# A change to a kernel

A Trainium2 kernel in Tile for eight cores. Each change is traced through the code before it is run; then its result is given, and at the end why.

## The inputs

From the reference program:

~~~python
kernel_name = 'mk_seq_preln_d1_jaxref_r2_2a0788'
~~~

The reference program's inputs, by name, type and shape, before any split over the cores:

~~~text
L0_attn_x: bfloat16 [4, 2048, 512]
L0_attn_Wq: bfloat16 [512, 1024]
L0_attn_Wk: bfloat16 [512, 1024]
L0_attn_Wv: bfloat16 [512, 1024]
L0_attn_Wo: bfloat16 [1024, 512]
L0_attn_Wa: bfloat16 [512, 16]
L0_attn_ba: bfloat16 [16]
L0_ffn_CB: bfloat16 [512, 512]
L0_ffn_SCB: bfloat16 [512]
L0_ffn_bias: bfloat16 [512]
~~~

## The kernel

This version passes the check below.

~~~python
from contextlib import ExitStack
import ml_dtypes
import numpy as np
from concourse import bass, mybir
from concourse.libnrt import PhysicalAddress, get_dma_mask_from_physical, logical_to_physical_core_id
BF = mybir.dt.bfloat16
F16 = mybir.dt.float16
F32 = mybir.dt.float32
AF = mybir.ActivationFunctionType
OP = mybir.AluOpType
ENG = mybir.EngineType
P = 128
D = 512
H = 16
NC = 8
BIG = 60000.0
GROUPS = [(c, c + 1) for c in range(NC)]
def input_shard_spec():
    return {"L0_attn_x": (("core_a", "core_b"), "hbm", None)}
def _peer(arm, r):
    lg = arm.logical - arm.logical % 8 + r
    ph = logical_to_physical_core_id(lg, arm.node_id_4, trn_type="TRN2")
    return ph, PhysicalAddress.from_phys(ph, node_id=arm.node_id_4)
def _popcount(m):
    return bin(m).count("1")
def _consts():
    t = np.arange(P)
    rh = np.zeros((96, H, P), np.float32)
    for b in range(H):
        rh[b, b, :] = -1
        rh[16 + b, b, :] = -1
    rh[32, :, :] = 1
    for m in range(1, 64):
        rh[32 + m, :, :] = ((t % 64) < m)[None, :]
    lh = np.zeros((64, 2, P), np.float32)
    lh[0, 0, 64:] = -BIG
    for m in range(1, 64):
        lh[m, 0, m] = -BIG
        lh[m, 1, 64 + m] = -BIG
    lh = np.repeat(lh[:, :, None, :], NC, axis=2)
    return rh.reshape(96, H * P).astype(np.float16), lh.reshape(64, 2 * NC * P).astype(np.float16)
def kernel(tc, ins, outs):
    nc = tc.nc
    x_d = ins["L0_attn_x"][0]
    out = outs[0].rearrange("b (h n) d -> (b h) n d", h=2)
    t_np = np.arange(P)
    every = nc.dram_tensor("gathered", [8, NC * P, D], BF)
    e_d = nc.dram_tensor("exp_l", [H, NC * P], BF)
    diag_d = nc.dram_tensor("diag_l", [NC, 2, H, H, P], F16)
    rh_n, lh_n = _consts()
    with ExitStack() as es:
        pool = lambda name, bufs=1, **k: es.enter_context(tc.sbuf_pool(name=name, bufs=bufs, **k))
        cst = pool("cst")
        keep = pool("keep")
        sm = pool("small", 4)
        work = pool("work", 2)
        ps = es.enter_context(tc.psum_pool(name="ps", bufs=1))
        mmt = lambda shape, dt=F32: ps.tile(shape, dt, name="mm", bufs=4)
        bigt = lambda: ps.tile([P, 2, 512], F32, name="big", bufs=2)
        nc.scalar.preload_act_table_set("natural_log_exp_and_others")
        xs = keep.tile([P, NC, D], BF, name="xs")
        xv = x_d.rearrange("(c p) d -> p c d", p=P)
        t8k = lambda shape: work.tile(shape, BF, name="t8k", bufs=6)
        t1k = lambda shape: work.tile(shape, BF, name="t1k", bufs=5)
        t4k = lambda shape, dt=BF: work.tile(shape, dt, name="t4k", bufs=9)
        wk = t8k([P, 4, 1024])
        wq = t8k([P, 4, 1024])
        wv = t8k([P, 4, 1024])
        cbf = t4k([P, 4, D])
        wview = {k: ins[k].rearrange("(o p) n -> p o n", p=P) for k in ("L0_attn_Wq", "L0_attn_Wk", "L0_attn_Wv", "L0_attn_Wo")}
        def wload(t, name, half):
            s = slice(half * 512, half * 512 + 512)
            nc.sync.dma_start(out=t[:, :, s], in_=wview[name][:, :, s])
        nc.sync.dma_start(out=xs[:, 0, :], in_=xv[:, 0, :])
        nc.sync.dma_start(out=xs[:, 1:3, :], in_=xv[:, 1:3, :])
        wload(wv, "L0_attn_Wv", 0)
        nc.sync.dma_start(out=xs[:, 3:5, :], in_=xv[:, 3:5, :])
        nc.sync.dma_start(out=xs[:, 5:8, :], in_=xv[:, 5:8, :])
        wload(wv, "L0_attn_Wv", 1)
        rh = [keep.tile([P, H, P], F16, name="rh%d" % k) for k in range(3)]
        for half in range(2):
            wload(wq, "L0_attn_Wq", half)
        for half in range(2):
            wload(wk, "L0_attn_Wk", half)
        scb = cst.tile([P, 4], BF, name="scb")
        nc.sync.dma_start(out=scb[:], in_=ins["L0_ffn_SCB"].rearrange("(o p) -> p o", p=P))
        nc.sync.dma_start(
            out=diag_d[:].rearrange("c k b e i -> (c k b) (e i)"),
            in_=nc.inline_tensor(np.zeros((1, H * P), np.float16), "c_zero")[0].partition_broadcast(2 * NC * H),
        )
        lh = keep.tile([P, 2, NC, P], F16, name="lh")
        nc.sync.dma_start(
            out=lh[64:128].rearrange("p a c j -> p (a c j)"), in_=nc.inline_tensor(lh_n, "c_lh")[:]
        )
        rh_c = nc.inline_tensor(rh_n, "c_rh")
        for k in range(3):
            nc.sync.dma_start(out=rh[k][32:128].rearrange("p h i -> p (h i)"), in_=rh_c[:])
        bias = cst.tile([P, D], BF, name="bias")
        nc.sync.dma_start(out=bias[:], in_=ins["L0_ffn_bias"][:].partition_broadcast(P))
        nc.sync.dma_start(out=cbf[:], in_=ins["L0_ffn_CB"].rearrange("(o p) k -> p o k", p=P))
        ident = cst.tile([P, P], BF, name="ident")
        nc.scalar.dma_start(out=ident[:], in_=nc.inline_tensor(np.eye(P, dtype=ml_dtypes.bfloat16), "c_ident")[:])
        wa = keep.tile([P, 4, H], BF, name="wa")
        nc.scalar.dma_start(out=wa[:], in_=ins["L0_attn_Wa"].rearrange("(o p) n -> p o n", p=P))
        ba2 = cst.tile([P, H], BF, name="ba2")
        nc.scalar.dma_start(out=ba2[:], in_=ins["L0_attn_ba"][:].partition_broadcast(P))
        tri = cst.tile([P, P], F16, name="tri")
        nc.scalar.dma_start(
            out=tri[:], in_=nc.inline_tensor((t_np[:, None] <= t_np[None, :]).astype(np.float16), "c_tri")[:]
        )
        ones = cst.tile([P, P], F16, name="ones")
        nc.gpsimd.memset(ones[:], 1.0)
        eps_ln = cst.tile([P, 1], F32, name="eps_ln")
        nc.gpsimd.memset(eps_ln[:], 1e-5)
        one_c = cst.tile([P, 1], F32, name="one_c")
        nc.gpsimd.memset(one_c[:], 1.0)
        gat = keep.tile([P, 7, D], BF, name="gat")
        sin = keep.tile([P, 8, 65], F32, name="sin")
        nc.gpsimd.memset(sin[:], 0.0)
        v1 = keep.tile([P, NC, H, 65], BF, name="v1")
        nc.gpsimd.memset(v1[:, :, :, 64:65], 1.0)
        sl = keep.tile([P, NC - 1, 8, 65], BF, name="sl")
        cc = es.enter_context(
            tc.collective(replica_groups=[list(range(8))], shared_outs=[sin[:], every[:], gat[:]], sems=1 + len(GROUPS))
        )
        xnt = keep.tile([P, 4, NC * P], BF, name="xnt")
        ktok, kpair = {}, [None]
        kt = keep.tile([P, 8, NC * P], BF, name="kt")
        cbt = keep.tile([P, 4, D], BF, name="cbt")
        w_all = keep.tile([P, NC, H], F32, name="w_all")
        dpair = keep.tile([P, NC, 8], F32, name="dpair")
        ppair = keep.tile([P, NC, 8], F32, name="ppair")
        fin = xs
        es.enter_context(tc.manual_schedule(engines={ENG.PE}))
        def layernorm(src, dst, tag):
            st = sm.tile([P, 6], F32, name="st_" + tag)
            nc.vector.bn_stats(st[:], src)
            mv = sm.tile([P, 2], F32, name="mv_" + tag)
            nc.vector.bn_aggr(mv[:], st[:])
            lv = sm.tile([P, 1], F32, name="lv_" + tag)
            nc.scalar.activation(lv[:], mv[:, 1:2], AF.Ln, bias=eps_ln[:])
            rs = sm.tile([P, 1], F32, name="rs_" + tag)
            nc.scalar.activation(rs[:], lv[:], AF.Exp, scale=-0.5)
            nc.vector.tensor_scalar(dst, src, mv[:, 0:1], rs[:], OP.subtract, OP.mult)
        last_dve = [None]
        def elu1(dst, src):
            e = t1k([P, D])
            nc.scalar.activation(e[:], src, AF.Exp)
            nc.vector.tensor_scalar(e[:], e[:], 1.0, None, OP.min)
            last_dve[0] = nc.vector.scalar_tensor_tensor(dst, src, 1.0, e[:], OP.add, OP.max)
        junk = mmt([P, D])
        for _ in range(40):
            nc.tensor.matmul(junk[:, 0:P], ones[:], ones[:], start=True, stop=True)
        gate = bigt()[:].rearrange("p a n -> p (a n)")
        xn_t = {}
        def stage_ln(c):
            xn_t[c] = t1k([P, D])
            layernorm(xs[:, c, :], xn_t[c][:], "a")
        def stage_t(c):
            tp = mmt([P, 4, P], BF)
            for o in range(4):
                nc.tensor.transpose(tp[:, o, :], xn_t[c][:, o * P : o * P + P], ident[:])
            nc.scalar.copy(xnt[:, :, c * P : c * P + P], tp[:])
        def stage_gate(c):
            for o in range(4):
                nc.tensor.matmul(
                    gate[:, c * H : c * H + H], xnt[:, o, c * P : c * P + P], wa[:, o, :], start=o == 0, stop=o == 3
                )
        def project(w, c, half):
            p = mmt([P, D])
            for o in range(4):
                nc.tensor.matmul(
                    p[:], xnt[:, o, c * P : c * P + P], w[:, o, half * 512 : half * 512 + 512], start=o == 0, stop=o == 3
                )
            return p
        def stage_k(c, half):
            p = project(wk, c, half)
            if half == 0:
                if c % 2 == 0:
                    kpair[0] = t4k([P, 2, 1024])
                ktok[c] = kpair[0][:, c % 2]
            elu1(ktok[c][:, half * 512 : half * 512 + 512], p[:])
        def stage_kt(c):
            tp = mmt([P, 8, P], BF)
            for p in range(8):
                nc.tensor.transpose(tp[:, p, :], ktok[c][:, p * P : p * P + P], ident[:])
            nc.scalar.copy(kt[:, :, c * P : c * P + P], tp[:])
        lh2 = keep.tile([P, 2, NC, H], F16, name="lh2")
        def stage_la():
            ba2f = cst.tile([P, H], F32, name="ba2f")
            nc.vector.tensor_scalar(ba2f[:], ba2[:], 2.0, None, OP.add)
            zb = work.tile([P, NC, H], F32, name="zb", bufs=1)
            nc.vector.tensor_tensor(
                zb[:], gate[:, 0:128].rearrange("p (c h) -> p c h", h=H),
                ba2f[:].unsqueeze(1).to_broadcast([P, NC, H]), OP.add,
            )
            za = work.tile([P, NC, H], F32, name="za", bufs=1)
            nc.scalar.activation(za[:], zb[:], AF.Abs)
            nc.scalar.activation(za[:], za[:], AF.Exp, scale=-1.0)
            nc.scalar.activation(za[:], za[:], AF.Ln, bias=one_c[:])
            la = work.tile([P, NC, H], F32, name="la", bufs=1)
            nc.vector.scalar_tensor_tensor(la[:], zb[:], 0.0, za[:], OP.min, OP.subtract)
            nc.vector.tensor_scalar(la[:], la[:], -87.0, None, OP.max)
            nc.vector.tensor_copy(lh2[:, 0], la[:])
            nc.vector.tensor_tensor(lh2[:, 1], la[:], lh2[:, 0], OP.subtract)
        def stage_lmm():
            lt = bigt()
            for c in range(NC):
                for part in range(2):
                    nc.tensor.matmul(
                        lt[0:16, c // 4, (c % 4) * P : (c % 4) * P + P], lh2[:, part, c, :], tri[:],
                        start=part == 0, stop=part == 1,
                    )
            ltv = lt[0:16].rearrange("p a n -> p (a n)")
            hl = t4k([H, 2, NC * P], F16)
            nc.vector.tensor_copy(hl[:, 0], ltv)
            nc.vector.tensor_tensor(hl[:, 1], ltv, hl[:, 0], OP.subtract)
            for part in range(2):
                nc.sync.dma_start(
                    out=bass.AP(
                        tensor=diag_d, offset=part * H * H * P,
                        ap=[[(H + 1) * P, H], [2 * H * H * P, NC], [1, P]],
                    ),
                    in_=hl[:, part].rearrange("p (c i) -> p c i", i=P),
                )
            for part in range(2):
                for a in range(2):
                    nc.sync.dma_start(
                        out=lh[32 + 16 * part : 48 + 16 * part, a],
                        in_=hl[:, part].rearrange("p (c i) -> p c i", i=P),
                    )
            for k, mat in ((1, tri), (2, ones)):
                for part in range(2):
                    nc.tensor.matmul(
                        gate[:, k * 128 : k * 128 + 128], mat[:], lh2[:, part], start=part == 0, stop=part == 1
                    )
            el = t4k([H, NC * P])
            nc.scalar.activation(el[:], ltv, AF.Exp)
            nc.sync.dma_start(out=e_d[:], in_=el[:])
            lsb = work.tile([P, NC, H], F32, name="zb", bufs=1)
            nc.vector.tensor_copy(lsb[:], gate[:, 128:256].rearrange("p (c h) -> p c h", h=H))
            tsb = work.tile([P, NC, H], F32, name="tsb", bufs=1)
            nc.vector.tensor_copy(tsb[:], gate[:, 256:384].rearrange("p (c h) -> p c h", h=H))
            nc.vector.tensor_tensor(w_all[:], tsb[:], lsb[:], OP.subtract)
            nc.scalar.activation(w_all[:], w_all[:], AF.Exp)
            cum = work.tile([P, NC, H], F32, name="cum", bufs=1)
            nc.gpsimd.memset(cum[:, 0, :], 0.0)
            for c in range(1, NC):
                nc.gpsimd.tensor_tensor(cum[:, c, :], cum[:, c - 1, :], tsb[:, c - 1, :], OP.add)
            for dst, src in ((dpair, tsb), (ppair, cum)):
                for par in range(2):
                    rows = slice(par * 64, par * 64 + 64)
                    nc.scalar.activation(
                        dst[rows], src[rows].rearrange("p c (i r) -> p c i r", r=2)[:, :, :, par], AF.Exp
                    )
        qt, qe, em = {}, {}, {}
        def stage_em(t2):
            em[t2] = t8k([P, 8, 512])
            ev = e_d[:].rearrange("(i r) n -> r i n", r=2)
            for par in range(2):
                nc.sync.dma_start(
                    out=em[t2][par * 64 : par * 64 + 64], in_=ev[par, :, t2 * 512 : t2 * 512 + 512].partition_broadcast(64)
                )
            qe[t2] = em[t2]
        def stage_q(t2, p):
            if p == 0:
                qt[t2] = t8k([P, 8, 512])
            pp = mmt([P, D])
            for o in range(4):
                nc.tensor.matmul(
                    pp[:], wq[:, o, p * P : p * P + P], xnt[:, o, t2 * 512 : t2 * 512 + 512], start=o == 0, stop=o == 3
                )
            elu1(qt[t2][:, p, :], pp[:])
        def stage_qe(t2, p):
            eng = nc.gpsimd if p % 2 else nc.vector
            eng.tensor_tensor(qe[t2][:, p, :], qt[t2][:, p, :], em[t2][:, p, :], OP.mult)
        dsb, at = {}, {}
        def stage_rh(c):
            nc.sync.dma_start(
                out=rh[c % 3][0:32].rearrange("p h i -> p (h i)"), in_=diag_d[c].rearrange("k b e i -> (k b) (e i)")
            )
        def stage_d(c, g):
            if g == 0:
                dsb[c] = t4k([P, 2, 2, 4, P])
            if True:
                for par in range(2):
                    dp = mmt([P, 4, P])
                    for a in range(2):
                        mv = rh[c % 3][:, g * 8 + par : g * 8 + 8 : 2, a * 64 : a * 64 + 64]
                        nc.tensor.matmul(dp[:, :, a * 64 : a * 64 + 64], lh[:, a, c, :], mv, start=True, stop=True)
                    nc.scalar.activation(dsb[c][:, g, par], dp[:], AF.Exp)
            if g == 1 and c + 3 < NC:
                stage_rh(c + 3)
        def stage_sc(c, g):
            t2, tl, tg = c // 4, slice((c % 4) * P, (c % 4) * P + P), slice(c * P, c * P + P)
            sc = bigt()
            scv = sc[:].rearrange("p r (i n) -> p r i n", n=P)
            for i in range(4):
                p = g * 4 + i
                for par in range(2):
                    rows = slice(par * 64, par * 64 + 64)
                    nc.tensor.matmul(scv[:, par, i, :], kt[rows, p, tg], qt[t2][rows, p, tl], start=True, stop=True)
            a = at[c, g] = dsb[c][:, g]
            nc.vector.tensor_tensor(a, scv, a, OP.mult)
        vw = {}
        def stage_v(c, half):
            p = project(wv, c, half)
            nc.scalar.copy(v1[:, c, half * 8 : half * 8 + 8, 0:64], p[:].rearrange("p (h d) -> p h d", d=64))
        def stage_vw(c):
            vw[c] = work.tile([P, H, 65], BF, name="vw", bufs=2)
            nc.gpsimd.tensor_tensor(
                vw[c][:], v1[:, c, :, :], w_all[:, c, :].unsqueeze(2).to_broadcast([P, H, 65]), OP.mult
            )
        s32 = [None]
        def stage_u(c):
            u = bigt()
            for p in range(8):
                for par in range(2):
                    h = 2 * p + par
                    nc.tensor.matmul(
                        u[par * 64 : par * 64 + 64, p // 4, (p % 4) * 65 : (p % 4) * 65 + 65],
                        ktok[c][:, h * 64 : h * 64 + 64], vw[c][:, h, :], start=True, stop=True,
                    )
            uv = u[:, :, 0:260].rearrange("p a (i d) -> p a i d", d=65)
            s_new = work.tile([P, 8, 65], F32, name="s32")
            sv = s_new[:].rearrange("p (a i) d -> p a i d", a=2)
            if c == 0:
                nc.vector.tensor_copy(sv, uv)
            else:
                tmp = work.tile([P, 8, 65], F32, name="s_tmp", bufs=1)
                nc.gpsimd.tensor_tensor(
                    tmp[:], s32[0][:], dpair[:, c, :].unsqueeze(2).to_broadcast([P, 8, 65]), OP.mult
                )
                nc.vector.tensor_tensor(sv, uv, tmp[:].rearrange("p (a i) d -> p a i d", a=2), OP.add)
            s32[0] = s_new
            if c + 1 < NC:
                nc.scalar.copy(sl[:, c, :, :], s_new[:])
        def exchange():
            s_out = s32[0]
            for arm in tc.SwitchCoreId([ENG.Pool], n=256):
                r = arm.logical % 8
                if r % 2 == 0:
                    ph, pa = _peer(arm, r + 1)
                    cc.remote_dma(
                        sin[:], s_out[:], remote_sem=cc.sems[0], pid=pa.pnc, routing_id=pa.rid,
                        dma_engine_mask=get_dma_mask_from_physical(arm.pa.phys, ph),
                    )
                else:
                    cc.wait_entry_barrier(synchronizes=[sin[:]])
                    ph, _ = _peer(arm, r - 1)
                    cc.wait_inc(cc.sems[0], _popcount(get_dma_mask_from_physical(ph, arm.pa.phys)), acquire=[sin[:]])
        def scale_cb():
            with tc.issue_after(last_dve[0].ins):
                scf = cst.tile([P, 4], F32, name="scf")
                nc.vector.tensor_scalar(scf[:], scb[:], 1.0 / 127.0, None, OP.mult)
                for o in range(4):
                    nc.vector.tensor_scalar(cbf[:, o, :], cbf[:, o, :], scf[:, o : o + 1], None, OP.mult)
        def stage_cb(o):
            tp = mmt([P, 4, P], BF)
            for k in range(4):
                nc.tensor.transpose(tp[:, k, :], cbf[:, o, k * P : k * P + P], ident[:])
            nc.scalar.copy(cbt[:, :, o * P : o * P + P], tp[:])
        sx, on, ot, x1t, x1b, yn, ynt = {}, {}, {}, {}, {}, {}, {}
        def stage_sx(c):
            sx[c] = work.tile([P, 8, 65], BF, name="sx")
            if c == 0:
                nc.gpsimd.tensor_copy(sx[c][:], sin[:])
                return
            st = work.tile([P, 8, 65], F32, name="s_tmp", bufs=1)
            nc.gpsimd.tensor_tensor(st[:], sin[:], ppair[:, c, :].unsqueeze(2).to_broadcast([P, 8, 65]), OP.mult)
            nc.gpsimd.tensor_tensor(sx[c][:], st[:], sl[:, c - 1, :, :], OP.add)
        def new_on(c):
            both = t4k([P, 2, 1024])
            on[c], ot[c] = both[:, 0], both[:, 1].rearrange("p (k n) -> p k n", n=P)
        def stage_av(c, groups):
            t2, tl = c // 4, slice((c % 4) * P, (c % 4) * P + P)
            if 0 in groups:
                new_on(c)
            ovs = {g: bigt() for g in groups}
            for g in groups:
                for i in range(4):
                    p = g * 4 + i
                    for par in range(2):
                        rows = slice(par * 64, par * 64 + 64)
                        nc.tensor.matmul(
                            ovs[g][:, par, i * 65 : i * 65 + 65], qe[t2][rows, p, tl], sx[c][rows, p, :],
                            start=i == 0, stop=False, skip_group_check=True,
                        )
            for g in groups:
                ov = ovs[g]
                for i in range(4):
                    for par in range(2):
                        h = g * 8 + 2 * i + par
                        nc.tensor.matmul(
                            ov[:, par, i * 65 : i * 65 + 65], at[c, g][:, par, i, :], v1[:, c, h, :],
                            start=False, stop=i == 3, skip_group_check=True,
                        )
                o4 = ov[:, :, 0:260].rearrange("p r (i d) -> p r i d", d=65)
                den = sm.tile([P, 2, 4], F32, name="den")
                nc.vector.tensor_scalar(den[:], o4[:, :, :, 64], 1e-6, None, OP.add)
                nc.vector.reciprocal(den[:], den[:])
                nc.vector.tensor_tensor(
                    on[c][:, g * 512 : g * 512 + 512].rearrange("p (i r d) -> p r i d", r=2, d=64),
                    o4[:, :, :, 0:64], den[:].unsqueeze(3).to_broadcast([P, 2, 4, 64]), OP.mult,
                )
        def stage_ot(c):
            tp = mmt([P, 8, P], BF)
            for p in range(8):
                nc.tensor.transpose(tp[:, p, :], on[c][:, p * P : p * P + P], ident[:])
            nc.scalar.copy(ot[c], tp[:])
        wo = [None]
        def load_wo():
            wo[0] = t8k([P, 8, D])
            nc.sync.dma_start(out=wo[0][:], in_=wview["L0_attn_Wo"])
        def stage_wo(c, mid):
            yp = mmt([P, D])
            for p in range(8):
                if p == 4:
                    mid()
                nc.tensor.matmul(yp[:], ot[c][:, p, :], wo[0][:, p, :], start=p == 0, stop=p == 7)
            x1 = work.tile([P, D], BF, name="x1")
            nc.vector.tensor_tensor(x1[:], yp[:], xs[:, c, :], OP.add)
            yn[c] = work.tile([P, D], BF, name="yn")
            layernorm(x1[:], yn[c][:], "b")
            x1b[c] = work.tile([P, D], F32, name="x1b")
            nc.gpsimd.tensor_tensor(x1b[c][:], x1[:], bias[:], OP.add)
        def stage_ynt(c):
            tp = mmt([P, 4, P], BF)
            for o in range(4):
                nc.tensor.transpose(tp[:, o, :], yn[c][:, o * P : o * P + P], ident[:])
            ynt[c] = work.tile([P, 4, P], BF, name="ynt")
            nc.scalar.copy(ynt[c][:], tp[:])
        def stage_ffn(c):
            fp = mmt([P, D])
            for o in range(4):
                nc.tensor.matmul(fp[:], ynt[c][:, o, :], cbt[:, o, :], start=o == 0, stop=o == 3)
            nc.vector.tensor_tensor(fin[:, c, :], fp[:], x1b[c][:], OP.add)
            for gi, (a, b) in enumerate(GROUPS):
                if b == c + 1:
                    store(gi, a, b)
        def store(gi, a, b):
            rows = slice(a * P, b * P)
            for arm in tc.SwitchCoreId([ENG.Pool, ENG.SP], n=256):
                r = arm.logical % 8
                last = b == NC
                if r:
                    ph, pa = _peer(arm, 0)
                    cc.remote_dma(
                        gat[:, r - 1, :] if last else every[r, rows, :],
                        fin[:, a, :],
                        remote_sem=cc.sems[1 + gi], pid=pa.pnc, routing_id=pa.rid,
                        dma_engine_mask=get_dma_mask_from_physical(arm.pa.phys, ph),
                    )
                else:
                    n = sum(_popcount(get_dma_mask_from_physical(_peer(arm, s)[0], arm.pa.phys)) for s in range(1, 8))
                    nc.sync.dma_start(out=out[0, rows, :], in_=fin[:, a, :])
                    if last:
                        cc.wait_inc(cc.sems[1 + gi], n, acquire=[gat[:]])
                        nc.sync.dma_start(out=out[1:8, rows, :].rearrange("r p d -> p r d"), in_=gat[:])
                    else:
                        cc.wait_inc(cc.sems[1 + gi], n, acquire=[every[:, rows, :]])
                        nc.sync.dma_start(out=out[1:8, rows, :], in_=every[1:8, rows, :])
        for c in range(3):
            stage_ln(c)
        stage_t(0)
        stage_t(1)
        for c in range(NC):
            if c + 3 < NC:
                stage_ln(c + 3)
            if c + 2 < NC:
                stage_t(c + 2)
            stage_gate(c)
            stage_v(c, 0)
        stage_la()
        nc.gpsimd.memset(lh[0:32], 1.0)
        for c in range(NC):
            stage_v(c, 1)
            if c == 4:
                stage_lmm()
                stage_em(0)
                for k in range(3):
                    stage_rh(k)
            stage_q(0, c)
        sc_list = [(c, g) for c in range(NC) for g in range(2)]
        d_list = list(sc_list)
        sc_next = lambda: stage_sc(*sc_list.pop(0)) if sc_list else None
        d_next = lambda: stage_d(*d_list.pop(0)) if d_list else None
        for c in range(NC):
            stage_k(c, 0)
            stage_k(c, 1)
            if c >= 1:
                d_next()
                stage_kt(c - 1)
            if c >= 2:
                stage_u(c - 2)
                sc_next()
            stage_vw(c)
            stage_qe(0, c)
            if c == 5:
                scale_cb()
        stage_em(1)
        d_next()
        stage_kt(NC - 1)
        stage_u(NC - 2)
        sc_next()
        for p in range(2):
            stage_q(1, p)
        stage_u(NC - 1)
        sc_next()
        exchange()
        d_next()
        for p in range(2, 8):
            stage_q(1, p)
            if p in (2, 3, 4, 5):
                stage_cb(p - 2)
            if p == 4:
                stage_sx(0)
                stage_sx(1)
        load_wo()
        for p in range(8):
            stage_qe(1, p)
        nop = lambda: None
        for k in range(NC + 2):
            more = len(sc_list) > 0
            if more:
                sc_next()
                d_next()
            if 1 <= k <= NC:
                stage_ot(k - 1)
            if k < NC:
                if k + 2 < NC:
                    stage_sx(k + 2)
                stage_av(k, [0] if more else [0, 1])
            if 3 <= k:
                stage_ffn(k - 3)
            if more:
                sc_next()
                d_next()
            second = (lambda: stage_av(k, [1])) if more else nop
            if 1 <= k <= NC:
                stage_wo(k - 1, second)
            else:
                second()
            if 2 <= k:
                stage_ynt(k - 2)
        stage_ffn(NC - 1)
~~~

## The check

Each version is built for the chip and then run in the instruction-level simulator with its race detector on. The run must end, and the outputs must be finite and agree with the reference within bounds. A version can fail by a data race, a semaphore race, a deadlock, NaN or inf, wrong values, a read of memory that it has not written, or a refusal by the build. The simulator fills memory that was never written with NaN and refuses most reads of bytes that still belong to an earlier tile. Tile gives a tile its slot at its first write; tiles of one tag take their slots in the order in which the code first writes them, while other ready work may be reordered; a deadlock over slots is found when the kernel is built.

## Change 1, to the kernel above

~~~diff
--- before.py
+++ after.py
@@ -23,22 +23,12 @@
     return ph, PhysicalAddress.from_phys(ph, node_id=arm.node_id_4)
 def _popcount(m):
     return bin(m).count("1")
-def _consts():
-    t = np.arange(P)
-    rh = np.zeros((96, H, P), np.float32)
+def _minus_one_hot():
+    rh = np.zeros((32, H, P), np.float32)
     for b in range(H):
         rh[b, b, :] = -1
         rh[16 + b, b, :] = -1
-    rh[32, :, :] = 1
-    for m in range(1, 64):
-        rh[32 + m, :, :] = ((t % 64) < m)[None, :]
-    lh = np.zeros((64, 2, P), np.float32)
-    lh[0, 0, 64:] = -BIG
-    for m in range(1, 64):
-        lh[m, 0, m] = -BIG
-        lh[m, 1, 64 + m] = -BIG
-    lh = np.repeat(lh[:, :, None, :], NC, axis=2)
-    return rh.reshape(96, H * P).astype(np.float16), lh.reshape(64, 2 * NC * P).astype(np.float16)
+    return rh.reshape(32, H * P).astype(np.float16)
 def kernel(tc, ins, outs):
     nc = tc.nc
     x_d = ins["L0_attn_x"][0]
@@ -47,7 +37,6 @@
     every = nc.dram_tensor("gathered", [8, NC * P, D], BF)
     e_d = nc.dram_tensor("exp_l", [H, NC * P], BF)
     diag_d = nc.dram_tensor("diag_l", [NC, 2, H, H, P], F16)
-    rh_n, lh_n = _consts()
     with ExitStack() as es:
         pool = lambda name, bufs=1, **k: es.enter_context(tc.sbuf_pool(name=name, bufs=bufs, **k))
         cst = pool("cst")
@@ -77,7 +66,7 @@
         nc.sync.dma_start(out=xs[:, 3:5, :], in_=xv[:, 3:5, :])
         nc.sync.dma_start(out=xs[:, 5:8, :], in_=xv[:, 5:8, :])
         wload(wv, "L0_attn_Wv", 1)
-        rh = [keep.tile([P, H, P], F16, name="rh%d" % k) for k in range(3)]
+        rh = [keep.tile([P, H, P], F16, name="rh%d" % k) for k in range(2)]
         for half in range(2):
             wload(wq, "L0_attn_Wq", half)
         for half in range(2):
@@ -88,13 +77,11 @@
             out=diag_d[:].rearrange("c k b e i -> (c k b) (e i)"),
             in_=nc.inline_tensor(np.zeros((1, H * P), np.float16), "c_zero")[0].partition_broadcast(2 * NC * H),
         )
-        lh = keep.tile([P, 2, NC, P], F16, name="lh")
-        nc.sync.dma_start(
-            out=lh[64:128].rearrange("p a c j -> p (a c j)"), in_=nc.inline_tensor(lh_n, "c_lh")[:]
-        )
-        rh_c = nc.inline_tensor(rh_n, "c_rh")
-        for k in range(3):
-            nc.sync.dma_start(out=rh[k][32:128].rearrange("p h i -> p (h i)"), in_=rh_c[:])
+        lh = keep.tile([P, NC // 2, P], F16, name="lh")
+        rh_c = nc.inline_tensor(_minus_one_hot(), "c_rh")
+        for k in range(2):
+            for q in (32, 96):
+                nc.sync.dma_start(out=rh[k][q : q + 32].rearrange("p h i -> p (h i)"), in_=rh_c[:])
         bias = cst.tile([P, D], BF, name="bias")
         nc.sync.dma_start(out=bias[:], in_=ins["L0_ffn_bias"][:].partition_broadcast(P))
         nc.sync.dma_start(out=cbf[:], in_=ins["L0_ffn_CB"].rearrange("(o p) k -> p o k", p=P))
@@ -114,7 +101,9 @@
         nc.gpsimd.memset(eps_ln[:], 1e-5)
         one_c = cst.tile([P, 1], F32, name="one_c")
         nc.gpsimd.memset(one_c[:], 1.0)
-        gat = keep.tile([P, 7, D], BF, name="gat")
+        gat = keep.tile([P, 2, 7, D], BF, name="gat")
+        for q in (0, 64):
+            nc.gpsimd.memset(lh[q : q + 32], 1.0)
         sin = keep.tile([P, 8, 65], F32, name="sin")
         nc.gpsimd.memset(sin[:], 0.0)
         v1 = keep.tile([P, NC, H, 65], BF, name="v1")
@@ -224,10 +213,10 @@
                     in_=hl[:, part].rearrange("p (c i) -> p c i", i=P),
                 )
             for part in range(2):
-                for a in range(2):
+                for odd in range(2):
+                    q = 64 * odd + 32 + 16 * part
                     nc.sync.dma_start(
-                        out=lh[32 + 16 * part : 48 + 16 * part, a],
-                        in_=hl[:, part].rearrange("p (c i) -> p c i", i=P),
+                        out=lh[q : q + 16], in_=hl[:, part].rearrange("p (k a i) -> p k a i", a=2, i=P)[:, :, odd]
                     )
             for k, mat in ((1, tri), (2, ones)):
                 for part in range(2):
@@ -275,22 +264,33 @@
             eng = nc.gpsimd if p % 2 else nc.vector
             eng.tensor_tensor(qe[t2][:, p, :], qt[t2][:, p, :], em[t2][:, p, :], OP.mult)
         dsb, at = {}, {}
-        def stage_rh(c):
-            nc.sync.dma_start(
-                out=rh[c % 3][0:32].rearrange("p h i -> p (h i)"), in_=diag_d[c].rearrange("k b e i -> (k b) (e i)")
-            )
-        def stage_d(c, g):
-            if g == 0:
-                dsb[c] = t4k([P, 2, 2, 4, P])
-            if True:
-                for par in range(2):
+        def stage_rh(k):
+            for odd in range(2):
+                nc.sync.dma_start(
+                    out=rh[k % 2][64 * odd : 64 * odd + 32].rearrange("p h i -> p (h i)"),
+                    in_=diag_d[2 * k + odd].rearrange("k b e i -> (k b) (e i)"),
+                )
+        def stage_d(k, g):
+            for par in range(2):
+                dps = []
+                for odd in range(2):
+                    if g == 0 and par == 0:
+                        dsb[2 * k + odd] = t4k([P, 2, 2, 4, P])
+                    rows = slice(64 * odd, 64 * odd + 64)
                     dp = mmt([P, 4, P])
-                    for a in range(2):
-                        mv = rh[c % 3][:, g * 8 + par : g * 8 + 8 : 2, a * 64 : a * 64 + 64]
-                        nc.tensor.matmul(dp[:, :, a * 64 : a * 64 + 64], lh[:, a, c, :], mv, start=True, stop=True)
-                    nc.scalar.activation(dsb[c][:, g, par], dp[:], AF.Exp)
-            if g == 1 and c + 3 < NC:
-                stage_rh(c + 3)
+                    nc.tensor.matmul(
+                        dp[:], lh[rows, k, :], rh[k % 2][rows, g * 8 + par : g * 8 + 8 : 2, :], start=True, stop=True
+                    )
+                    dps.append(dp)
+                for odd in range(2):
+                    nc.scalar.activation(dsb[2 * k + odd][:, g, par], dps[odd][:], AF.Exp)
+            for odd in range(2):
+                d = dsb[2 * k + odd][:, g].rearrange("p r i n -> p (r i) n")
+                nc.gpsimd.affine_select(
+                    out=d, in_=d, pattern=[[0, 8], [1, P]], compare_op=OP.is_ge, fill=0.0, base=0, channel_multiplier=-1
+                )
+            if g == 1 and k + 2 < NC // 2:
+                stage_rh(k + 2)
         def stage_sc(c, g):
             t2, tl, tg = c // 4, slice((c % 4) * P, (c % 4) * P + P), slice(c * P, c * P + P)
             sc = bigt()
@@ -442,11 +442,11 @@
             rows = slice(a * P, b * P)
             for arm in tc.SwitchCoreId([ENG.Pool, ENG.SP], n=256):
                 r = arm.logical % 8
-                last = b == NC
+                last = a - (NC - 2)
                 if r:
                     ph, pa = _peer(arm, 0)
                     cc.remote_dma(
-                        gat[:, r - 1, :] if last else every[r, rows, :],
+                        gat[:, last, r - 1, :] if last >= 0 else every[r, rows, :],
                         fin[:, a, :],
                         remote_sem=cc.sems[1 + gi], pid=pa.pnc, routing_id=pa.rid,
                         dma_engine_mask=get_dma_mask_from_physical(arm.pa.phys, ph),
@@ -454,9 +454,9 @@
                 else:
                     n = sum(_popcount(get_dma_mask_from_physical(_peer(arm, s)[0], arm.pa.phys)) for s in range(1, 8))
                     nc.sync.dma_start(out=out[0, rows, :], in_=fin[:, a, :])
-                    if last:
-                        cc.wait_inc(cc.sems[1 + gi], n, acquire=[gat[:]])
-                        nc.sync.dma_start(out=out[1:8, rows, :].rearrange("r p d -> p r d"), in_=gat[:])
+                    if last >= 0:
+                        cc.wait_inc(cc.sems[1 + gi], n, acquire=[gat[:, last]])
+                        nc.sync.dma_start(out=out[1:8, rows, :].rearrange("r p d -> p r d"), in_=gat[:, last])
                     else:
                         cc.wait_inc(cc.sems[1 + gi], n, acquire=[every[:, rows, :]])
                         nc.sync.dma_start(out=out[1:8, rows, :], in_=every[1:8, rows, :])
@@ -472,43 +472,41 @@
             stage_gate(c)
             stage_v(c, 0)
         stage_la()
-        nc.gpsimd.memset(lh[0:32], 1.0)
         for c in range(NC):
             stage_v(c, 1)
             if c == 4:
                 stage_lmm()
                 stage_em(0)
-                for k in range(3):
-                    stage_rh(k)
+                stage_rh(0)
+                stage_rh(1)
             stage_q(0, c)
         sc_list = [(c, g) for c in range(NC) for g in range(2)]
-        d_list = list(sc_list)
+        d_list = [(k, g) for k in range(NC // 2) for g in range(2)]
         sc_next = lambda: stage_sc(*sc_list.pop(0)) if sc_list else None
         d_next = lambda: stage_d(*d_list.pop(0)) if d_list else None
         for c in range(NC):
             stage_k(c, 0)
             stage_k(c, 1)
             if c >= 1:
-                d_next()
+                if c % 2:
+                    d_next()
                 stage_kt(c - 1)
             if c >= 2:
+                sc_next()
                 stage_u(c - 2)
-                sc_next()
             stage_vw(c)
             stage_qe(0, c)
             if c == 5:
                 scale_cb()
         stage_em(1)
-        d_next()
         stage_kt(NC - 1)
+        sc_next()
         stage_u(NC - 2)
-        sc_next()
         for p in range(2):
             stage_q(1, p)
+        sc_next()
         stage_u(NC - 1)
-        sc_next()
         exchange()
-        d_next()
         for p in range(2, 8):
             stage_q(1, p)
             if p in (2, 3, 4, 5):
@@ -516,6 +514,8 @@
             if p == 4:
                 stage_sx(0)
                 stage_sx(1)
+            if p in (5, 7):
+                d_next()
         load_wo()
         for p in range(8):
             stage_qe(1, p)
@@ -524,23 +524,25 @@
             more = len(sc_list) > 0
             if more:
                 sc_next()
-                d_next()
             if 1 <= k <= NC:
                 stage_ot(k - 1)
             if k < NC:
                 if k + 2 < NC:
                     stage_sx(k + 2)
                 stage_av(k, [0] if more else [0, 1])
+            if k == NC:
+                stage_ynt(k - 2)
             if 3 <= k:
                 stage_ffn(k - 3)
             if more:
                 sc_next()
+            if k in (1, 2):
                 d_next()
             second = (lambda: stage_av(k, [1])) if more else nop
             if 1 <= k <= NC:
                 stage_wo(k - 1, second)
             else:
                 second()
-            if 2 <= k:
+            if 2 <= k != NC:
                 stage_ynt(k - 2)
         stage_ffn(NC - 1)
~~~

### Trace

1. The hunks in order.
- `_consts` becomes `_minus_one_hot`: a [32, H*P] fp16 constant. The `-BIG` mask rows are gone.
- `rh` goes from three tiles to two. `lh` goes from [P,2,NC,P] to [P,4,P]. The `rh` constant is loaded into rows 32..63 and 96..127.
- `gat` becomes [P,2,7,D]. `lh[0:32]` and `lh[64:96]` are set to 1.0 early, and the later memset is removed.
- `stage_lmm` writes `lh` rows 32..63 and 96..127, one chunk parity in each half.
- `stage_rh(k)` and `stage_d(k, g)` now handle two chunks, 2k and 2k+1. Masking moves to `affine_select` on GpSimd. Tags touched are `mm` and `t4k`.
- `store` sends the last two groups through `gat`.
- The schedule changes: `d_list` has 8 pairs, the `d_next` calls move, `sc_next` moves before `stage_u`, and `stage_ynt` moves at k == 8.

2. Space, in bytes per partition. `rh` drops 3*4096 to 2*4096, so -4096. `lh` drops 4096 to 1024, so -3072. `gat` grows 7168 to 14336, so +7168. The sum is 0, so SBUF does not grow.

3. Do the operands of the new product have writers in all 64 rows of each half? For odd = 0, `lh` rows 0..31 are ones, and rows 32..47 and 48..63 are the two parts of L. `rh` rows 0..31 come from `diag_d[2k]`, and rows 32..63 are -1 one-hot. For odd = 1 the same holds at +64, since q = 64 + 32 + 16*part. The source `"p (k a i) -> p k a i"` indexed by `odd` is [16,4,128], matching `lh[q : q + 16]`. Chunk 2k+odd lands at index k. The product is L_i - L_j over [128, 4*128], one bank of 512 fp32. Every row has a writer.

4. Could the two matmuls collide, having different row tiles (rows 0..63 and 64..127)? The PSUM page of the Trainium skill says writes from different row tiles into one bank collide. Here each has its own `dp = mmt(...)`, and both are live at once, so they hold different banks. `mm` has 4 slots of one bank and `big` has 2 of two, 8 in all.

5. Does the mask agree with the old one? `affine_select` keeps i - j >= 0 with partition j and free index i; the old rows put -BIG exactly where i < j. The operand is SBUF, which GpSimd may access. Unmasked exponents for j > i are positive: with gate logits of ordinary size a 128-step sum of log-sigmoid is some tens, under the fp32 limit near 88. The printed lines do not bound it, so an inf before the select stays a small possibility.

6. `rh` reuse: `stage_rh(k + 2)` follows the reads of `stage_d(k, 1)` in the code, and the tracked dependence orders the write after them. `stage_rh(0)` and `stage_rh(1)` come after the `diag_d` writes in `stage_lmm`. This closes.

7. `store`: `last = a - 6`, so a = 0..5 gives a negative value and `every`; a = 6 gives `gat[:, 0]`; a = 7 gives `gat[:, 1]`. Each group has its own semaphore `cc.sems[1 + gi]`, and `acquire=[gat[:, last]]` covers the half read next. The shapes [P,7,D] agree.

8. The order of decay and score stages, by hand. `d_next` before the last loop: c = 1 gives (0,0), c = 3 (0,1), c = 5 (1,0), c = 7 (1,1), p = 5 (2,0), p = 7 (2,1). `sc_next`: c = 2 gives (0,0), c = 3 (0,1), c = 4 (1,0), c = 5 (1,1), c = 6 (2,0), c = 7 (2,1), then (3,0) and (3,1) after the loop. At c = 3, d (0,1) precedes sc (0,1). At c = 7, d (1,1) precedes sc (2,1). All these reads have earlier writers.

9. The last loop.
- k = 0: sc (4,0) and (4,1). These need d (2,0) and (2,1), both done.
- k = 1: sc (5,0) and (5,1), done likewise; then `if k in (1, 2): d_next()` runs d (3,0), which first writes `dsb[6]` and `dsb[7]` in group 0 only.
- k = 2: the first `sc_next` is (6,0), and d (3,0) has run. The second `sc_next` is (6,1). Only after it comes `d_next`, which runs d (3,1).

Does sc (6,1) then read group 1 of `dsb[6]` before its writer? `a = at[c, g] = dsb[c][:, g]` followed by `nc.vector.tensor_tensor(a, scv, a, OP.mult)` reads `dsb[6][:, 1]`. The only earlier writes to `dsb[6]` are `dsb[2 * k + odd][:, g, par]` with g = 0, the select on `[:, g]` with g = 0 and the multiply of sc (6,0), also with g = 0. Those 2048 bytes have no writer in this tile before the read. A dependence tracker cannot order the read after a write that is traced later; it makes d (3,1) wait for the read instead.

10. What is in those bytes? Nine `t4k` slots serve `cbf`, `hl`, `el`, four key pairs, eight `dsb` and the `on` tiles. `dsb[6]` comes well after the ninth allocation, so its slot was used earlier. Its second half holds an earlier tile's bytes, whose read the simulator refuses. Afterwards d (3,1) would also overwrite the scores of (6,1) with bare decay, so `stage_av(6, ...)` would be wrong as well.

11. Does a slot deadlock come before it, at build time? First writes: `cbf`, `hl`, `el`, pair 0, `dsb[0]`, `dsb[1]`, pair 2, pair 4, `dsb[2]` fill nine. `dsb[3]` and pair 6 take the slots of `hl` and `el`, long read by then. `dsb[4]` and `dsb[5]` at p = 5 take pairs 0 and 2, finished by `stage_u(3)`. `on[0]` and `on[1]` find pairs 4 and 6 or `cbf` free, the last read by `stage_cb(3)` before `d_next` at p = 5. At d (3,0) the live set is `dsb[1..5]`, `on[0]`, `on[1]`, plus two new ones: nine, which fits. `on[2]` follows `stage_wo(0)`, which frees `on[0]`. No cycle appears.

12. Remaining moves. At k = 8, `stage_ynt(6)` precedes `stage_ffn(5)`; `ynt` has two slots and `ynt[4]` was consumed at k = 7. `sc_next` before `stage_u` needs `kt` of chunks transposed earlier, which they are, and `big` alternates freely.

13. Weighing: the finding of step 9 holds on every schedule, because it lies in code order. The inf of step 5 is only possible. The forecast is that the run stops at the multiply of sc (6,1), on a read of half a tile that still belongs to an earlier tile; wrong values would be the consequence if the read were let through.

Verdict before the run: it reads memory that it has not written, or goes out of bounds (chance of passing: 3 in 100).

### Result

The version read memory that it had not written, or went out of bounds.

~~~text
concourse.bass_interp.WorkerFailure: Worker process crashed during simulation: 3 (exit code 1), 4 (exit code 1), 5 (exit code 1), 6 (exit code 1), 7 (exit code 1), 8 (exit code 1)
Worker 3 raised RuntimeError: Attempt to read data for sbuf tensor t4k_1844 (id: 166) accessed memory that's potentially conflicting with
- t4k_114 (line 54, id: 10)
(The other workers' errors are in this exception's `raised`, and on stderr.)
~~~

## Trying a fix

Steps 9 and 10 found this. `t4k_1844` is likely `dsb[6]`, whose group 1 half sc (6,1) reads at k = 2 before d (3,1) writes it; `t4k_114` is likely `cbf`. The repair must trace `d_next` before the second `sc_next`.

~~~diff
--- before.py
+++ after.py
@@ -535,8 +535,8 @@
             if 3 <= k:
                 stage_ffn(k - 3)
+            if k in (1, 2):
+                d_next()
             if more:
                 sc_next()
-            if k in (1, 2):
-                d_next()
             second = (lambda: stage_av(k, [1])) if more else nop
             if 1 <= k <= NC:
~~~

At k = 2, d (3,1) now fills group 1 of `dsb[6]` and `dsb[7]` before sc (6,1) reads it, and sc (6,0) needs only group 0, done at k = 1. First writes of `t4k` keep their order, so the count stays at nine live tiles in nine slots. The order of `mm` and of `big` within each tag is unchanged too. What the crash may have hid is the last loop's tail and the `gat` halves; both were retraced without a conflict. Chance of passing: 90 in 100.

The patched version passed the check.

The pass confirms that the program runs to its end with values in bounds once d (3,1) precedes sc (6,1); it was not run on a chip. The patch cures the fault and keeps the change whole. It gives up a little freedom: d (3,0) now also precedes sc (5,1), which does not need it. "must trace `d_next` before the second `sc_next`" is too strong: by the code, `if k in (0, 1):` at the old place would also trace d (3,1) before sc (6,1) (not run).

## Why change 1 failed

A read is ordered only after writes that the code traces before it, and this holds for each part of a tile: d (3,0) gave `dsb[6]` its slot but filled group 0 only. In the first kernel the `d_next()` straight after the first `sc_next()` ran d (6,1) at k = 2, before sc (6,1). The pairwise rewrite dropped that call.

By the code's order a chip would be harmed (not run): the multiply takes stale bytes, and d (3,1) then replaces the result with bare decay before `stage_av(6, [0, 1])`.

The trace in hindsight. Step 9 decided it, by counting the pops, and step 10 foresaw the refused read. Step 11 takes particular freed slots; the message only shows that a `t4k` slot once held by `t4k_114` was involved. The failing version was built and ran in the simulator, which settles step 11's deadlock question for it; the pass settles it for the patched version. Step 5's possible inf did no harm in the patched version, for the test inputs only. Step 10's second consequence, the scores of (6,1) overwritten, is gone in the patched version, because d (3,1) now precedes sc (6,1).

To carry over. When producer and consumer stages are popped from separate lists and the producer's unit is regrouped, list both sequences trip by trip through the last pops, and check that each part of a tile, not just the tile, is written before its first read.
